# A change to a kernel

A Trainium2 kernel in Tile for eight cores. Each change is traced through the code before it is run; then its result is given, and at the end why.

## The inputs

From the reference program:

~~~python
kernel_name = 'mk_flamingo_gated_d1_seqx_r4_ee90e2'
~~~

The reference program's inputs, by name, type and shape, before any split over the cores:

~~~text
x: bfloat16 [4, 1024, 256]
ctx_1024: bfloat16 [4, 77, 256]
mask_BxSxS2_ff0: bfloat16 [4, 1024, 77]
g_xattn: bfloat16 [1]
g_ffn: bfloat16 [1]
L0_xattn_Wq: bfloat16 [256, 256]
L0_xattn_Wk: bfloat16 [256, 256]
L0_xattn_Wv: bfloat16 [256, 256]
L0_ffn_P_w: bfloat16 [64, 256]
L0_ffn_U1: bfloat16 [12, 64]
L0_ffn_U2: bfloat16 [12, 64]
L0_ffn_U3: bfloat16 [12, 64]
L0_ffn_W1: bfloat16 [12, 256, 256]
L0_ffn_W2: bfloat16 [12, 256, 256]
L0_ffn_b2: bfloat16 [12, 256]
~~~

## The kernel

This version passes the check below.

~~~python
import concourse.bass as bass
import concourse.tile as tile
from concourse import mybir
from concourse.libnrt import PhysicalAddress, get_dma_mask_from_physical, logical_to_physical_core_id
from concourse.masks import make_identity
F32 = mybir.dt.float32
BF16 = mybir.dt.bfloat16
ACT = mybir.ActivationFunctionType
OP = mybir.AluOpType
AX = mybir.AxisListType
ENG = mybir.EngineType
E, D, TT, NK = 12, 256, 4, 77
def input_shard_spec():
    q, h = ("core_a", "core_b"), "hbm"
    return {
        "x": (q, h, None),
        "ctx_1024": (q, None, None),
        "mask_BxSxS2_ff0": (q, h, None),
        "L0_ffn_W1": (q, h, None),
        "L0_ffn_W2": (q, h, None),
    }
def kernel(tc, ins, outs):
    nc = tc.nc
    out = outs[0]
    x, ctx, mask = ins["x"], ins["ctx_1024"], ins["mask_BxSxS2_ff0"]
    wq, wk, wv = ins["L0_xattn_Wq"], ins["L0_xattn_Wk"], ins["L0_xattn_Wv"]
    pw, w1, w2, b2 = ins["L0_ffn_P_w"], ins["L0_ffn_W1"], ins["L0_ffn_W2"], ins["L0_ffn_b2"]
    us = [ins["L0_ffn_U3"], ins["L0_ffn_U1"], ins["L0_ffn_U2"]]
    with tc.sbuf_pool(name="const", bufs=1) as cp, tc.psum_pool(name="ps", bufs=1) as pp, \
            tc.tile_pool(name="dram", bufs=1, space=bass.MemoryType.DRAM) as dp, \
            tc.manual_schedule(engines={ENG.PE, ENG.DVE, ENG.Activation, ENG.Pool, ENG.SP}):
        def T(shape, dt, name):
            return cp.tile(shape, dt, name=name)
        def bank(b, shape, dt, name):
            return pp.tile(shape, dt, name=name, tag=f"b{b}", bufs=1)
        V, A, P, G = nc.vector, nc.scalar, nc.tensor, nc.gpsimd
        xv = x[0, :, :].rearrange("(p i) d -> p i d", i=TT)
        x_sb = T([128, TT, D], BF16, "x_sb")
        ctx_sb = T([NK, D], BF16, "ctx_sb")
        wq_sb = T([128, 2, D], BF16, "wq_sb")
        wk_sb = T([128, 2, D], BF16, "wk_sb")
        wv_sb = T([128, 2, D], BF16, "wv_sb")
        mask_sb = T([128, TT, NK], BF16, "mask_sb")
        u_sb = T([3 * E, 64], BF16, "u_sb")
        pw_sb = T([64, D], BF16, "pw_sb")
        b2_sb = T([E, D], BF16, "b2_sb")
        g_sb = T([128, 2], BF16, "g_sb")
        w1_sb = T([128, 3, D], BF16, "w1_sb")
        w2_sb = T([128, 3, D], BF16, "w2_sb")
        ident = T([128, 128], BF16, "ident")
        make_identity(nc, ident[:])
        nc.sync.dma_start(out=wk_sb[:], in_=wk[:, :].rearrange("(a p) d -> p a d", p=128))
        A.dma_start(out=wq_sb[:], in_=wq[:, :].rearrange("(a p) d -> p a d", p=128))
        G.dma_start(out=ctx_sb[:], in_=ctx[0, :, :])
        nc.sync.dma_start(out=x_sb[:, 0:2, :], in_=xv[:, 0:2, :])
        G.dma_start(out=w1_sb[:], in_=w1[:, :, :].rearrange("e o d -> o e d"))
        nc.sync.dma_start(out=wv_sb[:], in_=wv[:, :].rearrange("(a p) d -> p a d", p=128))
        nc.sync.dma_start(out=x_sb[:, 2:4, :], in_=xv[:, 2:4, :])
        nc.sync.dma_start(out=mask_sb[:], in_=mask[0, :, :].rearrange("(p i) k -> p i k", i=TT))
        G.dma_start(out=w2_sb[:], in_=w2[:, :, :].rearrange("e o d -> o e d"))
        nc.sync.dma_start(out=g_sb[:, 0:1], in_=ins["g_xattn"][0:1].partition_broadcast(128))
        nc.sync.dma_start(out=g_sb[:, 1:2], in_=ins["g_ffn"][0:1].partition_broadcast(128))
        for g in range(3):
            nc.sync.dma_start(out=u_sb[g * E:(g + 1) * E, :], in_=us[g][:, :])
        nc.sync.dma_start(out=pw_sb[:], in_=pw[:, :])
        nc.sync.dma_start(out=b2_sb[:], in_=b2[:, :])
        zero = T([128, 256], BF16, "zero")
        V.memset(zero[:], 0.0)
        mhalf = T([128, 2], F32, "mhalf")
        V.memset(mhalf[:], -0.5)
        w1a = T([128, 8, 3 * D], BF16, "w1a")
        w2a = T([128, 8, 3 * D], BF16, "w2a")
        every = [T([128, 8, D], BF16, f"every{i}") for i in range(TT)]
        xc = T([128, TT, D], BF16, "xc")
        xmean = T([128, TT, 2], F32, "xmean")
        rs1 = T([128, TT], F32, "rs1")
        xcT = T([128, TT, 2, 128], BF16, "xcT")
        x1c = T([128, TT, D], BF16, "x1c")
        m1 = T([128, TT], F32, "m1")
        x1T = T([128, 2, TT, 128], BF16, "x1T")
        cw = T([128, TT, 3, E], BF16, "cw")
        cT = T([3 * E, TT, 128], BF16, "cT")
        fac = T([128, TT, 3], F32, "fac")
        mvq = [T([128, 3], F32, f"mvq{h}") for h in range(2)]
        fach = T([128, 2], F32, "fach")
        st1 = T([128, TT, 6], F32, "st1")
        st = T([128, TT, 6], F32, "st")
        gt = T([128, 2], F32, "gt")
        mq = T([128, 2, NK], BF16, "mq")
        v_sb = T([NK, D + 1], BF16, "v_sb")
        pu = T([128, 2, 3 * E], BF16, "pu")
        sm = T([128, TT, NK], F32, "sm")
        p = T([128, TT, NK], BF16, "p")
        pT = T([NK, TT, 128], BF16, "pT")
        nmx = T([128, TT], F32, "nmx")
        ssum = T([128, TT], F32, "ssum")
        rsum = T([128, TT], F32, "rsum")
        sq = T([128, TT, D], BF16, "sq")
        ve = T([128, TT], F32, "ve")
        vf = T([128, TT], F32, "vf")
        t8 = T([128, TT, 3, 8], F32, "t8")
        zm = T([128, TT, 3, E], F32, "zm")
        ez = T([128, TT, 3, E], F32, "ez")
        sel = T([128, TT, 3, E], F32, "sel")
        den = T([128, TT, 3], F32, "den")
        live = {}
        with tc.collective(replica_groups=[list(range(8))], sems=2 + TT,
                           shared_outs=[w1a[:], w2a[:]] + [t[:] for t in every]) as cc:
            sems = cc.sems
            def warm(n, b=7):
                w = bank(b, [128, 128], F32, "warm")
                for _ in range(n):
                    P.matmul(w[:], lhsT=zero[:, 0:128], rhs=zero[:, 0:128], start=True, stop=True)
            def ln_stat(i):
                V.bn_stats(st[:, i, :], x_sb[:, i, :])
            def ln_aggr(i):
                V.bn_aggr(xmean[:, i, :], st[:, i, :])
            def ln_cen(i):
                V.tensor_scalar(xc[:, i, :], x_sb[:, i, :], xmean[:, i, 0:1], None, OP.subtract)
            def ln_rs(h):
                sl = slice(2 * h, 2 * h + 2)
                G.tensor_scalar(ve[:, sl], xmean[:, sl, 1], 1e-5, None, OP.add)
                G.tensor_tensor(rs1[:, sl], ve[:, sl], mhalf[:], OP.pow)
            def ln_tr(i, b):
                h = i // 2
                if i % 2 == 0:
                    live["xcT", h] = bank(b, [128, 2, 2, 128], BF16, "xcT_ps")
                for k in range(2):
                    P.transpose(live["xcT", h][:, i % 2, k, :], xc[:, i, k * 128:(k + 1) * 128], ident[:])
            def ln_evac(h, eng):
                eng(xcT[:, 2 * h:2 * h + 2], live["xcT", h][:])
            def scores(h, b):
                live["s", h] = bank(b, [128, 2, NK], F32, "s_ps")
                for j in range(2):
                    for k in range(2):
                        P.matmul(live["s", h][:, j, :], lhsT=xcT[:, 2 * h + j, k, :], rhs=mq[:, k, :],
                                 start=(k == 0), stop=(k == 1))
            def smax(h):
                for j in range(2):
                    i = 2 * h + j
                    V.scalar_tensor_tensor(sm[:, i, :], live["s", h][:, j, :], rs1[:, i:i + 1], mask_sb[:, i, :],
                                           OP.mult, OP.add)
                V.tensor_reduce(nmx[:, 2 * h:2 * h + 2], sm[:, 2 * h:2 * h + 2, :], AX.X, OP.max, negate=True)
            def sexp(i):
                A.activation(p[:, i, :], sm[:, i, :], ACT.Exp, bias=nmx[:, i:i + 1], accum_out=ssum[:, i:i + 1])
            def precip(i):
                V.reciprocal(rsum[:, i:i + 1], ssum[:, i:i + 1])
            def pscale(i):
                V.tensor_scalar(p[:, i, :], p[:, i, :], rsum[:, i:i + 1], None, OP.mult)
            def ptr(i, b):
                h = i // 2
                if i % 2 == 0:
                    live["pT", h] = bank(b, [NK, 2, 128], BF16, "pT_ps")
                P.transpose(live["pT", h][:, i % 2, :], p[:, i, :], ident[:])
            def ptevac(h, eng):
                eng(pT[:, 2 * h:2 * h + 2, :], live["pT", h][:])
            def x1_pre(h, bt, bo):
                def place(bs, w, name):
                    if len(bs) == 2:
                        return [bank(b, [128, w], F32, name)[:] for b in bs]
                    t = bank(bs[0], [128, 2, w], F32, name)
                    return [t[:, 0], t[:, 1]]
                live["x1T", h], live["o", h] = place(bt, 256, "x1T_ps"), place(bo, D, "o_ps")
                for k in range(2):
                    P.matmul(live["x1T", h][k], lhsT=ident[:], rhs=xcT[:, 2 * h:2 * h + 2, k, :],
                             start=(k == 0 or len(bt) == 2), stop=False, skip_group_check=True)
                for j in range(2):
                    for k in range(2):
                        P.matmul(live["o", h][j][:, k * 128:(k + 1) * 128], lhsT=xcT[:, 2 * h + j, k, :], rhs=ident[:],
                                 start=(k == 0 and (j == 0 or len(bo) == 2)), stop=False, skip_group_check=True)
            def x1_T(h):
                for k in range(2):
                    P.matmul(live["x1T", h][k], lhsT=v_sb[:, k * 128:(k + 1) * 128],
                             rhs=pT[:, 2 * h:2 * h + 2, :], start=False, stop=True, skip_group_check=True)
            def x1_o(h):
                for j in range(2):
                    P.matmul(live["o", h][j], lhsT=pT[:, 2 * h + j, :], rhs=v_sb[:, 0:D], start=False, stop=True,
                             skip_group_check=True)
            def x1_m(h, bz):
                live["z", h] = bank(bz, [128, 80], F32, "z_ps")
                for j in range(2):
                    P.matmul(live["z", h][:, 72 + j:73 + j], lhsT=pT[:, 2 * h + j, :], rhs=v_sb[:, D:D + 1], start=True,
                             stop=True)
            def x1evac(h):
                V.tensor_copy(x1T[:, 0, 2 * h:2 * h + 2, :].rearrange("p i t -> p (i t)"), live["x1T", h][0])
                A.copy(x1T[:, 1, 2 * h:2 * h + 2, :].rearrange("p i t -> p (i t)"), live["x1T", h][1])
            def square_a(i):
                A.activation(sq[:, i, :], live["o", i // 2][i % 2], ACT.Square, scale=1.0 / 16.0,
                             accum_out=mvq[i // 2][:, 2:3])
            def square_v(i):
                V.bn_stats(st1[:, i, :], live["o", i // 2][i % 2])
                V.bn_aggr(mvq[i // 2][:, 0:2], st1[:, i, :])
            def mean1(h):
                V.tensor_tensor(m1[:, 2 * h:2 * h + 2], live["z", h][:, 72:74], xmean[:, 2 * h:2 * h + 2, 0], OP.add)
            def rstd2(h):
                sl = slice(2 * h, 2 * h + 2)
                G.tensor_scalar(vf[:, sl], mvq[h][:, 1:3], 1e-5, None, OP.add)
                G.tensor_tensor(fac[:, sl, 1], vf[:, sl], mhalf[:], OP.pow)
            def zmm(h):
                for j in range(2):
                    for k in range(2):
                        P.matmul(live["z", h][:, 36 * j:36 * j + 36], lhsT=x1T[:, k, 2 * h + j, :],
                                 rhs=pu[:, k, :], start=(k == 0), stop=(k == 1))
            def zv(h):
                return live["z", h][:, 0:72].rearrange("p (j g e) -> p j g e", j=2, g=3)
            def top(h, gs):
                sl = slice(2 * h, 2 * h + 2)
                z = zv(h)
                for j in range(2):
                    for g in gs:
                        V.max(t8[:, 2 * h + j, g, :], z[:, j, g, :])
                g = slice(gs[0], gs[-1] + 1, 2 if len(gs) == 2 else 1)
                V.tensor_tensor(zm[:, sl, g], z[:, :, g], t8[:, sl, g, 0:1].to_broadcast([128, 2, len(gs), E]),
                                OP.subtract)
            def rexp(h, gs):
                g = slice(gs[0], gs[-1] + 1, 2 if len(gs) == 2 else 1)
                for i in range(2 * h, 2 * h + 2):
                    A.activation(ez[:, i, g], zm[:, i, g], ACT.Exp, scale=fac[:, i, 1:2])
            def rtanh(h):
                G.tensor_scalar(fach[:], fac[:, 2 * h:2 * h + 2, 1], 0.5, None, OP.mult)
                for i in range(2 * h, 2 * h + 2):
                    A.activation(ez[:, i], zm[:, i], ACT.Tanh, scale=fach[:, i % 2:i % 2 + 1])
            def tanh_exp(h):
                sl = slice(2 * h, 2 * h + 2)
                V.tensor_scalar(zm[:, sl], ez[:, sl], -1.0, 1.0, OP.mult, OP.add)
                V.reciprocal(zm[:, sl], zm[:, sl])
                V.scalar_tensor_tensor(ez[:, sl], ez[:, sl], 1.0, zm[:, sl], OP.add, OP.mult)
            def pick(h, gs, dst):
                z = zv(h)
                for i in range(2 * h, 2 * h + 2):
                    for g in gs:
                        V.scalar_tensor_tensor(dst[:, i, g], z[:, i % 2, g], t8[:, i, g, 2:3], ez[:, i, g],
                                               OP.is_ge, OP.mult, accum_out=den[:, i, g:g + 1])
            def norm(h, gs):
                sl = slice(2 * h, 2 * h + 2)
                gg = slice(gs[0], gs[-1] + 1, 2 if len(gs) == 2 else 1)
                V.reciprocal(den[:, sl, gg], den[:, sl, gg])
                V.tensor_tensor(den[:, sl, gg], den[:, sl, gg], fac[:, sl, gg], OP.mult)
            def weigh(h, gs):
                sl = slice(2 * h, 2 * h + 2)
                gg = slice(gs[0], gs[-1] + 1, 2 if len(gs) == 2 else 1)
                V.tensor_tensor(cw[:, sl, gg], sel[:, sl, gg],
                                den[:, sl, gg].unsqueeze(3).to_broadcast([128, 2, len(gs), E]), OP.mult)
            def ctr(h, b):
                live["cT", h] = bank(b, [3 * E, 2, 128], BF16, "cT_ps")
                for j in range(2):
                    P.transpose(live["cT", h][:, j, :], cw[:, 2 * h + j].rearrange("p g e -> p (g e)"), ident[:])
            def ctevac(h, eng):
                eng(cT[:, 2 * h:2 * h + 2, :], live["cT", h][:])
            def bounce_out(h, g):
                cd = dp.tile([E, 256], BF16, name=f"cd{h}{g}")
                nc.sync.dma_start(out=cd[:],
                                  in_=cT[g * E:(g + 1) * E, 2 * h:2 * h + 2, :].rearrange("e i t -> e (i t)"))
                return cd
            def bounce_in(h, g, cd):
                cb = T([128, E, 256], BF16, f"cb{h}{g}")
                for e in (0, 6):
                    nc.sync.dma_start(out=cb[:, e:e + 6, :], in_=cd[e:e + 6, :].partition_broadcast(128))
                return cb
            def wtr(src, n, b):
                live["w", n] = bank(b, [128, 3, 2, 128], BF16, f"wloc_ps{n}")
                for e in range(3):
                    for k in range(2):
                        P.transpose(live["w", n][:, e, k, :], src[:, e, k * 128:(k + 1) * 128], ident[:])
            def wevac(n, dst, eng):
                loc = T([128, 3, 2, 128], BF16, f"wloc{n}")
                eng(loc[:], live["w", n][:])
                inc = cc.remote_dma_broadcast_einops(dst[:], loc[:].rearrange("p e k o -> p (e k o)"),
                                                     remote_sem=sems[n], repeat="R p f -> S p R f")
                cc.wait_inc(sems[n], inc, acquire=[dst[:]])
            warm(22)
            wk2 = bank(5, [128, 2, D], F32, "wk2")
            for m in range(2):
                for k in range(2):
                    P.matmul(wk2[:, m, :], lhsT=wk_sb[:, k, m * 128:(m + 1) * 128], rhs=wq_sb[:, k, :],
                             start=(k == 0), stop=(k == 1))
            gt_w = T([128, 2, D], BF16, "gt_w")
            A.mul(gt_w[:], wk2[:], 1.0 / 16.0)
            ctxT = T([128, 2, NK + 1], BF16, "ctxT")
            ct_ps = bank(6, [128, 2, NK + 1], BF16, "ctxT_ps")
            for k in range(2):
                P.transpose(ct_ps[:, k, 0:NK], ctx_sb[:, k * 128:(k + 1) * 128], ident[0:NK, 0:NK])
            ln_stat(0)
            ln_stat(1)
            V.tensor_copy(ctxT[:, :, 0:NK], ct_ps[:, :, 0:NK])
            ln_aggr(0)
            ln_aggr(1)
            ln_cen(0)
            ln_cen(1)
            ln_rs(0)
            warm(3)
            mq_ps = bank(2, [128, 2, NK], F32, "mq_ps")
            for m in range(2):
                for k in range(2):
                    P.matmul(mq_ps[:, m, :], lhsT=gt_w[:, k, m * 128:(m + 1) * 128], rhs=ctxT[:, k, 0:NK],
                             start=(k == 0), stop=(k == 1))
            ln_tr(0, 0)
            ln_tr(1, 0)
            A.copy(mq[:], mq_ps[:])
            ln_evac(0, V.tensor_copy)
            ln_stat(2)
            wvT = T([128, 2, D + 1], BF16, "wvT")
            wsum = T([128, 2], F32, "wsum")
            wv_ps = bank(3, [128, 2, D], BF16, "wvT_ps")
            for k in range(2):
                for h in range(2):
                    P.transpose(wv_ps[:, k, h * 128:(h + 1) * 128], wv_sb[:, h, k * 128:(k + 1) * 128], ident[:])
            for k in range(2):
                A.activation(wvT[:, k, 0:D], wv_ps[:, k, :], ACT.Copy, accum_out=wsum[:, k:k + 1])
            scores(0, 2)
            wtr(w1_sb, 0, 6)
            smax(0)
            G.tensor_scalar(wvT[:, :, D], wsum[:], 1.0 / D, None, OP.mult)
            A.activation(gt[:, 0:1], g_sb[:, 0:1], ACT.Tanh)
            A.activation(gt[:, 1:2], g_sb[:, 1:2], ACT.Tanh)
            uT = T([64, 3 * E], BF16, "uT")
            u_ps = bank(3, [64, 3 * E], BF16, "uT_ps")
            P.transpose(u_ps[:], u_sb[:], ident[0:3 * E, 0:3 * E])
            A.copy(uT[:], u_ps[:])
            wevac(0, w1a, A.copy)
            v_ps = bank(4, [NK, D + 1], F32, "v_ps")
            for k in range(2):
                P.matmul(v_ps[:], lhsT=ctxT[:, k, 0:NK], rhs=wvT[:, k, :], start=(k == 0), stop=(k == 1))
            pu_ps = bank(3, [128, 2, 3 * E], F32, "pu_ps")
            for m in range(2):
                P.matmul(pu_ps[:, m, :], lhsT=pw_sb[:, m * 128:(m + 1) * 128], rhs=uT[:], start=True, stop=True)
            sexp(0)
            sexp(1)
            nvm = T([NK, 1], F32, "nvm")
            V.tensor_scalar(nvm[:], v_ps[:, D:D + 1], gt[0:NK, 0:1], -1.0, OP.mult, OP.mult)
            ln_stat(3)
            V.tensor_scalar(v_sb[:, D:D + 1], nvm[:], -1.0, None, OP.mult)
            precip(0)
            ln_aggr(2)
            pscale(0)
            ln_aggr(3)
            ln_rs(1)
            precip(1)
            ln_cen(2)
            pscale(1)
            ln_cen(3)
            A.activation(v_sb[:, 0:D], v_ps[:, 0:D], ACT.Identity, bias=nvm[:], scale=gt[0:NK, 0:1])
            A.copy(pu[:], pu_ps[:])
            wtr(w2_sb, 1, 6)
            wevac(1, w2a, A.copy)
            ptr(0, 1)
            ptr(1, 1)
            ptevac(0, V.tensor_copy)
            x1_pre(0, (0, 4), (7, 2))
            ln_tr(2, 3)
            ln_tr(3, 3)
            ln_evac(1, A.copy)
            x1_o(0)
            x1_T(0)
            square_v(0)
            square_a(1)
            rstd2(0)
            x1evac(0)
            x1_m(0, 1)
            warm(5, 7)
            zmm(0)
            scores(1, 5)
            warm(4, 7)
            top(0, [1])
            rexp(0, [1])
            top(0, [0, 2])
            rexp(0, [0, 2])
            pick(0, [1], cw)
            V.tensor_copy(fac[:, :, 0:3:2], gt[:, 1:2].unsqueeze(2).to_broadcast([128, TT, 2]))
            warm(8, 7)
            xs_all = T([128, E, 2, 256], BF16, "xs_all")
            hT = T([128, 2, TT, 128], BF16, "hT")
            hs_all = T([128, 2, E, 256], BF16, "hs_all")
            yo = T([128, TT, D], BF16, "yo")
            cb0 = T([128, E, 256], BF16, "cb0")
            hsc = T([128, 2, 256], F32, "hsc")
            rowf = T([128, 256], F32, "rowf")
            denb = T([128, 2], BF16, "denb")
            def cbroad(q, b):
                e = 2 * q
                cps = bank(b, [128, 2, 2, 128], F32, "cb_ps")
                for ee in range(2):
                    for j in range(2):
                        P.matmul(cps[:, ee, j, :], lhsT=cw[:, j, 1, e + ee:e + ee + 1].to_broadcast([128, 128]),
                                 rhs=ident[:], start=True, stop=True)
                    if q == 0:
                        A.copy(cb0[:, ee, :], cps[:, ee].rearrange("p j t -> p (j t)"))
                if q:
                    A.copy(cb0[:, e:e + 2, :], cps[:].rearrange("p a j t -> p a (j t)"))
            def xs(h, e, cb, eng=V):
                eng.tensor_tensor(xs_all[:, e], x1T[:, :, 2 * h:2 * h + 2, :].rearrange("p k i t -> p k (i t)"),
                                cb[:, e, :].unsqueeze(1).to_broadcast([128, 2, 256]), OP.mult)
            def hs(h, k, e, cb):
                ht = hT[:, k, 2 * h:2 * h + 2, :].rearrange("p i t -> p (i t)")
                V.tensor_tensor(hs_all[:, k, e:e + 2, :], cb[:, e:e + 2, :],
                                ht.unsqueeze(1).to_broadcast([128, 2, 256]), OP.mult)
            def mm1(e, m):
                for k in range(2):
                    c0 = (2 * (e % 3) + k) * 128
                    P.matmul(live["hp"][m], lhsT=w1a[:, 2 * (e // 3) + m, c0:c0 + 128],
                             rhs=xs_all[:, e, k, :], start=(e == 0 and k == 0), stop=(e == E - 1 and k == 1))
            def gelu(h, m, src):
                A.activation(hT[:, m, 2 * h:2 * h + 2, :].rearrange("p i t -> p (i t)"), src, ACT.Gelu)
            def mm2(e, k, j):
                q = e // 3
                c0 = (2 * (e % 3) + k) * 128
                P.matmul(live["y"][j], lhsT=hs_all[:, k, e, j * 128:(j + 1) * 128],
                         rhs=w2a[:, 2 * q:2 * q + 2, c0:c0 + 128], start=False,
                         stop=(e == E - 1 and k == 1), skip_group_check=True)
            def yinit(h, b):
                live["y"] = [bank(bb, [128, D], F32, "y")[:] for bb in b]
                for j in range(2):
                    i = 2 * h + j
                    P.matmul(live["y"][j], lhsT=cT[0:E, i, :], rhs=b2_sb[:], start=True, stop=False,
                             skip_group_check=True)
                    for k in range(2):
                        P.matmul(live["y"][j][:, k * 128:(k + 1) * 128], lhsT=x1T[:, k, i, :], rhs=ident[:],
                                 start=False, stop=False, skip_group_check=True)
            def finish(h, j):
                i = 2 * h + j
                V.tensor_scalar(yo[:, i, :], live["y"][j], m1[:, i:i + 1], None, OP.add)
                view = out.rearrange("b (h p i) d -> p (b h) i d", h=2, p=128)[:, :, i, :]
                for arm in tc.SwitchCoreId([ENG.Pool, ENG.SP], n=128):
                    rank, base = arm.logical % 8, arm.logical - arm.logical % 8
                    phys = [logical_to_physical_core_id(base + r, arm.node_id_4) for r in range(8)]
                    masks = [get_dma_mask_from_physical(q, phys[0]) for q in phys]
                    if rank:
                        pa = PhysicalAddress.from_phys(phys[0], node_id=arm.node_id_4)
                        cc.remote_dma(every[i][:, rank, :], yo[:, i, :], remote_sem=sems[2 + i], pid=pa.pnc,
                                      routing_id=pa.rid, dma_engine_mask=masks[rank])
                    else:
                        nc.sync.dma_start(out=view[:, 0, :], in_=yo[:, i, :])
                        cc.wait_inc(sems[2 + i], sum(bin(m).count("1") for m in masks[1:]), acquire=[every[i][:]])
                        nc.sync.dma_start(out=view[:, 1:8, :], in_=every[i][:, 1:8, :])
            cds = {}
            def b_bounce():
                cds[1] = bounce_out(1, 1)
                cds[2] = bounce_out(1, 2)
                cds["cb1"] = bounce_in(1, 1, cds[1])
                cds["cb2"] = bounce_in(1, 2, cds[2])
            def a_bounce():
                cds["a2"] = bounce_in(0, 2, bounce_out(0, 2))
            def row_factor(b):
                V.tensor_copy(denb[:], den[:, 0:2, 1])
                rp = bank(b, [128, 2, 128], F32, "row_ps")
                for j in range(2):
                    P.matmul(rp[:, j, :], lhsT=denb[:, j:j + 1].to_broadcast([128, 128]), rhs=ident[:],
                             start=True, stop=True)
                A.copy(rowf[:], rp[:].rearrange("p j t -> p (j t)"))
            ALL = [0, 1, 2]
            junk = T([128, 1], F32, "junk")
            live["hp"] = [bank(b, [128, 256], F32, "hp")[:] for b in (0, 4)]
            def both(e):
                mm1(e, 0)
                mm1(e, 1)
            def gelu_a(m):
                V.tensor_tensor(hsc[:, m, :], live["hp"][m], rowf[:], OP.mult)
                gelu(0, m, hsc[:, m, :])
            cbroad(0, 7)
            cbroad(5, 2)
            pick(0, [0, 2], sel)
            norm(0, ALL)
            xs(0, 0, cb0)
            weigh(0, [0, 2])
            mean1(0)
            xs(0, 1, cb0)
            xs(0, 10, cb0, G)
            xs(0, 11, cb0, G)
            smax(1)
            ctr(0, 1)
            ctevac(0, V.tensor_copy)
            a_bounce()
            both(0)
            cbroad(1, 7)
            both(1)
            x1_pre(1, (5,), (6,))
            cbroad(4, 2)
            xs(0, 2, cb0)
            xs(0, 3, cb0)
            sexp(2)
            sexp(3)
            both(2)
            cbroad(2, 7)
            xs(0, 8, cb0, G)
            xs(0, 9, cb0, G)
            precip(2)
            precip(3)
            pscale(2)
            pscale(3)
            both(3)
            cbroad(3, 2)
            ptr(2, 3)
            ptr(3, 3)
            xs(0, 4, cb0)
            ptevac(1, V.tensor_copy)
            xs(0, 5, cb0)
            both(4)
            x1_o(1)
            x1_T(1)
            square_v(2)
            square_a(3)
            x1evac(1)
            rstd2(1)
            both(5)
            row_factor(7)
            xs(0, 6, cb0)
            xs(0, 7, cb0)
            x1_m(1, 3)
            zmm(1)
            for e in (6, 7, 8, 9, 10, 11):
                mm1(e, 0)
            top(1, ALL)
            rexp(1, ALL)
            A.activation(junk[:], gt[:, 0:1], ACT.Gelu)
            gelu_a(0)
            for e in (6, 7, 8, 9, 10, 11):
                mm1(e, 1)
            pick(1, ALL, sel)
            hs(0, 0, 0, cds["a2"])
            norm(1, ALL)
            hs(0, 0, 2, cds["a2"])
            weigh(1, ALL)
            gelu_a(1)
            hs(0, 0, 4, cds["a2"])
            mean1(1)
            yinit(0, (1, 6))
            for e in range(6, E, 2):
                hs(0, 0, e, cds["a2"])
            ctr(1, 5)
            ctevac(1, A.copy)
            b_bounce()
            for e in range(E):
                mm2(e, 0, 0)
            for e in range(E):
                mm2(e, 0, 1)
            for e in range(0, E, 2):
                hs(0, 1, e, cds["a2"])
            for e in range(E):
                mm2(e, 1, 0)
            finish(0, 0)
            for e in range(4):
                xs(1, e, cds["cb1"])
            for e in range(E):
                mm2(e, 1, 1)
            finish(0, 1)
            for e in range(4, E):
                xs(1, e, cds["cb1"])
            live["hp"] = [bank(b, [128, 256], F32, "hp")[:] for b in (0, 4)]
            for e in range(E // 2):
                mm1(e, 0)
                mm1(e, 1)
            for e in range(E // 2, E):
                mm1(e, 0)
            gelu(1, 0, live["hp"][0])
            for e in range(E // 2, E):
                mm1(e, 1)
            yinit(1, (2, 3))
            gelu(1, 1, live["hp"][1])
            for k in range(2):
                for e in range(0, E, 2):
                    hs(1, k, e, cds["cb2"])
            for j in range(2):
                for e in range(E):
                    mm2(e, 0, j)
            for j in range(2):
                for e in range(E):
                    mm2(e, 1, j)
                finish(1, j)
~~~

## The check

Each version is built for the chip and then run in the instruction-level simulator with its race detector on. The run must end, and the outputs must be finite and agree with the reference within bounds. A version can fail by a data race, a semaphore race, a deadlock, NaN or inf, wrong values, a read of memory that it has not written, or a refusal by the build. The simulator fills memory that was never written with NaN and refuses most reads of bytes that still belong to an earlier tile. Tile gives a tile its slot at its first write; tiles of one tag take their slots in the order in which the code first writes them, while other ready work may be reordered; a deadlock over slots is found when the kernel is built.

## Change 1, to the kernel above

~~~diff
--- before.py
+++ after.py
@@ -104,7 +104,7 @@
         sel = T([128, TT, 3, E], F32, "sel")
         den = T([128, TT, 3], F32, "den")
         live = {}
-        with tc.collective(replica_groups=[list(range(8))], sems=2 + TT,
+        with tc.collective(replica_groups=[list(range(8))], sems=2 + 2 * TT,
                            shared_outs=[w1a[:], w2a[:]] + [t[:] for t in every]) as cc:
             sems = cc.sems
             def warm(n, b=7):
@@ -376,17 +376,14 @@
             hsc = T([128, 2, 256], F32, "hsc")
             rowf = T([128, 256], F32, "rowf")
             denb = T([128, 2], BF16, "denb")
-            def cbroad(q, b):
-                e = 2 * q
-                cps = bank(b, [128, 2, 2, 128], F32, "cb_ps")
-                for ee in range(2):
+            def cbroad(es, b):
+                n = len(es)
+                cps = bank(b, [128, n, 2, 128], F32, "cb_ps")
+                for ee, e in enumerate(es):
                     for j in range(2):
-                        P.matmul(cps[:, ee, j, :], lhsT=cw[:, j, 1, e + ee:e + ee + 1].to_broadcast([128, 128]),
+                        P.matmul(cps[:, ee, j, :], lhsT=cw[:, j, 1, e:e + 1].to_broadcast([128, 128]),
                                  rhs=ident[:], start=True, stop=True)
-                    if q == 0:
-                        A.copy(cb0[:, ee, :], cps[:, ee].rearrange("p j t -> p (j t)"))
-                if q:
-                    A.copy(cb0[:, e:e + 2, :], cps[:].rearrange("p a j t -> p a (j t)"))
+                A.copy(cb0[:, es[0]:es[0] + n, :], cps[:].rearrange("p a j t -> p a (j t)"))
             def xs(h, e, cb, eng=V):
                 eng.tensor_tensor(xs_all[:, e], x1T[:, :, 2 * h:2 * h + 2, :].rearrange("p k i t -> p k (i t)"),
                                 cb[:, e, :].unsqueeze(1).to_broadcast([128, 2, 256]), OP.mult)
@@ -427,7 +424,8 @@
                     if rank:
                         pa = PhysicalAddress.from_phys(phys[0], node_id=arm.node_id_4)
                         cc.remote_dma(every[i][:, rank, :], yo[:, i, :], remote_sem=sems[2 + i], pid=pa.pnc,
-                                      routing_id=pa.rid, dma_engine_mask=masks[rank])
+                                      routing_id=pa.rid, dma_engine_mask=masks[rank], local_sem=sems[2 + TT + i])
+                        cc.wait_inc(sems[2 + TT + i], bin(masks[rank]).count("1"), acquire_for_writing=[yo[:, i, :]])
                     else:
                         nc.sync.dma_start(out=view[:, 0, :], in_=yo[:, i, :])
                         cc.wait_inc(sems[2 + i], sum(bin(m).count("1") for m in masks[1:]), acquire=[every[i][:]])
@@ -456,41 +454,44 @@
             def gelu_a(m):
                 V.tensor_tensor(hsc[:, m, :], live["hp"][m], rowf[:], OP.mult)
                 gelu(0, m, hsc[:, m, :])
-            cbroad(0, 7)
-            cbroad(5, 2)
+            cbroad([0], 7)
+            cbroad([1], 2)
+            cbroad([10, 11], 3)
             pick(0, [0, 2], sel)
+            xs(0, 0, cb0)
             norm(0, ALL)
-            xs(0, 0, cb0)
+            xs(0, 1, cb0)
             weigh(0, [0, 2])
             mean1(0)
-            xs(0, 1, cb0)
             xs(0, 10, cb0, G)
-            xs(0, 11, cb0, G)
+            cbroad([2, 3], 7)
+            ctr(0, 1)
+            both(0)
             smax(1)
-            ctr(0, 1)
             ctevac(0, V.tensor_copy)
             a_bounce()
-            both(0)
-            cbroad(1, 7)
+            cbroad([8, 9], 2)
             both(1)
-            x1_pre(1, (5,), (6,))
-            cbroad(4, 2)
+            row_factor(6)
+            xs(0, 11, cb0, G)
+            xs(0, 8, cb0, G)
             xs(0, 2, cb0)
             xs(0, 3, cb0)
             sexp(2)
             sexp(3)
             both(2)
-            cbroad(2, 7)
-            xs(0, 8, cb0, G)
-            xs(0, 9, cb0, G)
+            cbroad([4, 5], 3)
+            x1_pre(1, (5,), (6,))
             precip(2)
             precip(3)
             pscale(2)
             pscale(3)
+            xs(0, 9, cb0, G)
             both(3)
-            cbroad(3, 2)
-            ptr(2, 3)
-            ptr(3, 3)
+            cbroad([6, 7], 7)
+            ptr(2, 1)
+            ptr(3, 1)
+            A.activation(junk[:], gt[:, 0:1], ACT.Gelu)
             xs(0, 4, cb0)
             ptevac(1, V.tensor_copy)
             xs(0, 5, cb0)
@@ -498,37 +499,37 @@
             x1_o(1)
             x1_T(1)
             square_v(2)
+            x1evac(1)
             square_a(3)
-            x1evac(1)
             rstd2(1)
             both(5)
-            row_factor(7)
             xs(0, 6, cb0)
             xs(0, 7, cb0)
+            yinit(0, (1, 2))
             x1_m(1, 3)
             zmm(1)
-            for e in (6, 7, 8, 9, 10, 11):
+            for e in range(6, E):
                 mm1(e, 0)
             top(1, ALL)
-            rexp(1, ALL)
-            A.activation(junk[:], gt[:, 0:1], ACT.Gelu)
+            rtanh(1)
+            tanh_exp(1)
+            pick(1, ALL, sel)
+            norm(1, ALL)
             gelu_a(0)
-            for e in (6, 7, 8, 9, 10, 11):
+            weigh(1, ALL)
+            mean1(1)
+            for e in range(6, 9):
                 mm1(e, 1)
-            pick(1, ALL, sel)
-            hs(0, 0, 0, cds["a2"])
-            norm(1, ALL)
-            hs(0, 0, 2, cds["a2"])
-            weigh(1, ALL)
+            ctr(1, 5)
+            ctevac(1, V.tensor_copy)
+            b_bounce()
+            for e in range(9, E):
+                mm1(e, 1)
+            for e in range(0, 6, 2):
+                hs(0, 0, e, cds["a2"])
             gelu_a(1)
-            hs(0, 0, 4, cds["a2"])
-            mean1(1)
-            yinit(0, (1, 6))
             for e in range(6, E, 2):
                 hs(0, 0, e, cds["a2"])
-            ctr(1, 5)
-            ctevac(1, A.copy)
-            b_bounce()
             for e in range(E):
                 mm2(e, 0, 0)
             for e in range(E):
@@ -554,7 +555,7 @@
             gelu(1, 0, live["hp"][0])
             for e in range(E // 2, E):
                 mm1(e, 1)
-            yinit(1, (2, 3))
+            yinit(1, (3, 7))
             gelu(1, 1, live["hp"][1])
             for k in range(2):
                 for e in range(0, E, 2):
~~~

### Trace

1. The hunks, in order.
 - `sems=2 + TT` becomes `2 + 2 * TT`: 6 semaphores become 10.
 - `cbroad(q, b)` becomes `cbroad(es, b)`: PSUM tile `[128, n, 2, 128]`, a single copy into `cb0[:, es[0]:es[0]+n, :]`.
 - `finish`: `remote_dma` gains `local_sem=sems[2 + TT + i]`, and the nonzero-rank arm gains a `wait_inc` with `acquire_for_writing=[yo[:, i, :]]`.
 - The first-half pipeline is reordered. The `cbroad` calls use banks 7, 2, 3, 7, 2, 3, 7; `row_factor` moves from 7 to 6, `ptr(2/3)` from 3 to 1, and the Gelu preload of `junk` comes earlier.
 - `yinit(0)` moves earlier and from banks (1, 6) to (1, 2); `rexp(1)` becomes `rtanh(1)` plus `tanh_exp(1)`; `ctr(1,5)`, `ctevac(1)` (now on V) and `b_bounce` move before the last half-0 `mm1`; `gelu_a(1)` moves.
 - `yinit(1)` moves from banks (2, 3) to (3, 7).

2. `cbroad` coverage. The lists are [0], [1], [10,11], [2,3], [8,9], [4,5], [6,7]: every e in 0..11 exactly once, each list contiguous, so `es[0]:es[0] + n` names the right rows. For n=2 the tile is 2·2·128·4 = 2048 bytes, one bank; for n=1 it is 1024. The rearrange gives [128,n,256] on both sides. Each matmul has `start=True` on its own 128 columns and nothing accumulates afterwards. The Trainium skill says such a start clears bits, not data, so the four results coexist in one bank. Closed.

3. Is each `cb0` row written before its reader in code order? `xs(0,0)` follows `cbroad([0])`; `xs(0,1)` follows [1]; `xs(0,10,G)` and `xs(0,11,G)` follow [10,11]; `xs(0,8,G)` and `xs(0,9,G)` follow [8,9]; 2,3 follow [2,3]; 4,5 follow [4,5]; 6,7 follow [6,7]. `both(0..5)` each follow their `xs`, and `mm1(6..11,0)` come after all of them. Closed.

4. Bank by bank: does a new tile's first write wait on an access that comes later on a blocked engine?
 - b7: warm, cb[0], cb[2,3], cb[6,7], then `yinit(1)` y[1]. Each cb tile is read by its own A.copy at once.
 - b2: o(0)[1] (read by `square_a(1)`), cb[1], cb[8,9], then `yinit(0)` y[1], held until `finish(0,1)`. Nothing else takes b2 afterwards, as `yinit(1)` no longer does.
 - b3: xcT(1), cb[10,11], cb[4,5], z(1), then `yinit(1)` y[0]. z(1) is last read by `pick(1)` and `mean1(1)`, both earlier.
 - b1: z(0), cT(0), pT(1), y[0]. `ctr(0,1)` follows `mean1(0)`, the last z(0) reader; `ptr(2,1)` follows `ctevac(0)`; `yinit(0)` follows `ptevac(1)`.
 - b6: w2 transpose, row_ps, o(1). `x1_pre(1)` follows the `rowf` copy.
 - b5: s(1), x1T(1), cT(1). `smax(1)` precedes `x1_pre(1)`; both halves of `x1evac(1)` precede `ctr(1,5)`.
 - b0, b4: hp, read by `gelu_a`, then the second hp after `finish(0,1)`.
 No tile is replaced while a later line still reads it.

5. Could in-order queues form a cycle?
 - PE: cb0, cb1, cb10-11, cb2-3, `ctr(0)`, both(0), cb8-9, both(1), row, both(2), cb4-5, x1_pre(1), both(3), cb6-7, ptr, both(4), x1_o...
 - A: the matching copies, `rowf`, sexp(2,3), cb4-5, cb6-7, junk, the x1evac half, square_a(3), Tanh.
 - V: pick, xs0, norm, xs1, weigh, mean1, smax, ctevac, `denb`, xs2, xs3, precip/pscale, xs4, ptevac, xs5, square_v, x1evac, xs6, xs7, top, tanh_exp...
 `ctr(0)` needs `weigh`, earlier on V. `row_ps` needs `denb`, which V reaches after `ctevac(0)`, which needs only `ctr(0)`. `xs4` needs A's cb4-5 copy, after sexp, which needs `smax(1)`. `both(4)` needs `xs4`; `x1_o(1)` needs `ptevac`, before `xs5`. All edges point backwards in code order.
 Late part: V's `gelu_a(0)` needs `mm1(11,0)`, issued on PE before `ctr(1,5)`; `ctr(1,5)` needs `weigh(1)`, after `gelu_a(0)`. `mm1(9..11,1)` then run and `gelu_a(1)` follows. No cycle.

6. Pool queue: xs10, xs11, xs8, xs9, `rstd2(1)`, the `fach` product. `rstd2(1)` needs `square_a(3)`/`square_v(2)`, which do not need any later Pool work. `fach` reads `fac[:, 2:4, 1]`, written just before by `rstd2(1)`, with SBUF operands throughout, legal for an engine without PSUM access. The Trainium skill warns that consecutive Pool instructions are no barrier between cores; these use matching partitions, and Tile tracks the dependency.

7. Is the Tanh form the same value? `zm` = z − max ≤ 0, t = tanh(rstd·zm/2). `tanh_exp` forms 1−t, in [1,2), its reciprocal, then (t+1)/(1−t) = exp(rstd·zm). At the maximum t=0 gives 1, so `den` stays nonzero. For very negative x, t+1 cancels, with absolute error near 1e-7 beside a leading weight of 1. `fach[:, i % 2]` is column 0 for i=2 and 1 for i=3, matching `fac` rows 2 and 3. `ez[:, 2:4]` is wholly written before `pick(1, ALL, sel)`. Closed without NaN or wrong values.

8. Does moving `row_factor` change its operand? It reads `den[:, 0:2, 1]` after `norm(0, ALL)`; `norm(1)` touches only rows 2:4. Same value, and `rowf` exists before `gelu_a(0)`.

9. Early `yinit(0,(1,2))`: it reads `cT[0:E, 0:2]` from `ctevac(0)` and `x1T` of half 0, both written. Its start matmul covers all 256 columns; later ones accumulate. Between it and `mm2`, PE starts groups only in b3 and b5, with hp continuing in b0/b4, so the partial sum's bits in b1 and b2 are not cleared.

10. `ctr(1,5)` sits inside the open hp[1] group in b4. A transpose clears its own bank's bits only, b5, so hp is untouched. `ctevac(1)` on V copies bf16 PSUM to SBUF, legal. `b_bounce` follows it. The half-0 `hs(0,0,·)` need `hT` k=0 from `gelu_a(0)`, earlier; `hs(0,1,·)` follow `gelu_a(1)`.

11. Semaphores. i runs 0..3, so local indices are 6..9, within 10, disjoint from 0, 1 and from 2..5. Each is used by one transfer per core. The awaited count is the popcount of `masks[rank]`, the same per-transfer unit by which rank 0 sums the remote increments. Could the wait hang? It needs only the core's own send to finish, and that send depends on no later instruction here. On rank 0 these semaphores are neither raised nor awaited. `yo[:, i, :]` is written once per i, so the acquire blocks no later write. Whether `local_sem` counts in this unit lies in the builder, not in a printed line; nothing printed contradicts it.

12. Weighing. Banks, queue order, values and coverage all close. The riskiest new access is the local completion wait on `sems[2 + TT + i]`, closed as far as printed by `bin(masks[rank]).count("1")` matching rank 0's per-mask count; next is `yinit(0,(1,2))`, closed by steps 4 and 9. The forecast is a pass, with residual doubt on the remote-send interface.

Verdict before the run: it passes the check (chance of passing: 81 in 100).

### Result

The version passed the check.

## Why change 1 passed

A near version deadlocked:

~~~text
concourse.bass_interp.DeadlockException: Deadlock detected!
Tile cT_ps_432 (needed by I-433, InstMatmult from kernel.py::246) is waiting for a slot of tag 'b1' of pool 'ps' (bufs=1); all of that tag's slots are held by z_ps_344.
If the tiles on a line above must be live at the same time, raise bufs= for their tag or give some of them another tag.
Core 0, ins I-434, InstMatmult from kernel.py::246 deadlocked waiting for instruction I-433, InstMatmult from kernel.py::246 to start in instruction I-434
Core 0, ins I-435, InstMatmult from kernel.py::396 deadlocked waiting for instruction I-434, InstMatmult from kernel.py::246 to start in instruction I-435
[cut]
~~~

From that version to this one:

~~~diff
--- before.py
+++ after.py
@@ -224,5 +224,6 @@
                 sl = slice(2 * h, 2 * h + 2)
                 V.tensor_scalar(zm[:, sl], ez[:, sl], -1.0, 1.0, OP.mult, OP.add)
-                V.scalar_tensor_tensor(ez[:, sl], ez[:, sl], 1.0, zm[:, sl], OP.add, OP.divide)
+                V.reciprocal(zm[:, sl], zm[:, sl])
+                V.scalar_tensor_tensor(ez[:, sl], ez[:, sl], 1.0, zm[:, sl], OP.add, OP.mult)
             def pick(h, gs, dst):
                 z = zv(h)
@@ -462,4 +463,5 @@
             xs(0, 1, cb0)
             weigh(0, [0, 2])
+            mean1(0)
             xs(0, 10, cb0, G)
             cbroad([2, 3], 7)
@@ -470,5 +472,4 @@
             a_bounce()
             cbroad([8, 9], 2)
-            mean1(0)
             both(1)
             row_factor(6)
~~~

The change could most easily have broken at bank 1, whose tag `b1` has one slot. `z_ps` of half 0 holds it from `x1_m(0, 1)`, and `ctr(0, 1)` needs it for `cT_ps`. The last reader of that `z` is `mean1(0)`, which reads `live["z", h][:, 72:74]`. Here `mean1(0)` stands right after `weigh(0, [0, 2])`, before `ctr(0, 1)`, so the slot can be released before the transposes ask for it.

The near version had `mean1(0)` after `a_bounce()` and `cbroad([8, 9], 2)`. Its message says `cT_ps_432` waits for tag 'b1', held by `z_ps_344`. The cycle, read from the printed order: V reaches the late `mean1(0)` only after `ctevac(0, V.tensor_copy)`, which needs the transposes into `cT_ps`, which need the slot that `mean1(0)` must free. The rule comes from the message and the check's text: a tile of a one-slot tag cannot be written until the earlier tile's accesses are over.

The other differing line replaces `OP.divide` by a reciprocal and `OP.mult`; the message does not concern it.

On a chip. No chip run of this version is shown, and a pass in the simulator leaves that open.

The trace in hindsight. The forecast was right. Step 4 decided it: "`ctr(0,1)` follows `mean1(0)`, the last z(0) reader" is the order that the near version broke, and step 5 has `mean1(0)` before `ctevac(0)` on V.

Step 9 holds: from `yinit(0, (1, 2))` to half 0's first `mm2`, PE starts groups only in b3 and b5. Step 11 is false in "On rank 0 these semaphores are neither raised nor awaited": the arms announce different totals on these slots, so the join pads rank 0's arm up to the largest, and every announced count is waited for at the end of the kernel. The verdict does not turn on it.

Step 11 left the unit of `local_sem` to the builder. The passing run settles that the announced counts agree in the simulator. Its question "Could the wait hang?" closes more simply at the call: `cc.wait_inc` by default executes nothing there and holds back later writes of `yo[:, i, :]`, of which there are none. A count that never arrived would still have hung the end of the kernel, where every announced count is waited for.

To carry over. When a reordering moves a tile's last reader or reuses a PSUM tag with one slot, check that every reader of the old tile precedes, on its in-order queue, any instruction that depends on the new tile's first write.
